# Image-and-text fusion layer: softmax attention, then a block-quantised gated feed-forward

A Trainium2 kernel in raw Bass, and a series of changes to it. Each change is traced through the code, then its result is given.

The kernel projects image-token and text tiles to three head tensors, runs attention over quads of four heads, and ends with a residual and a block-quantised gated feed-forward. `run_steps` drives the tile phases as software pipelines with a lag per stage, and `run_quads` drives attention: the first and last batch are unrolled and the middle ones run in `Fori`. Pool splits keys and values into three bf16 terms and scales the transposed rows into `qs`. PE forms scores and weighted sums in PSUM, ACT takes exponentials, DVE takes maxima and moves data, and SP issues the DMAs. Nothing is scheduled automatically: dependencies across engines, and those within one engine that need it, are kept by semaphore counts, most of which grow by a fixed amount per tile or quad.

## The inputs

The reference program's inputs, by name, type and shape:

~~~text
x: float32 [8, 3, 96, 96]
txt: float32 [8, 512, 256]
L0_tok_W: float32 [256, 768]
L0_tok_b: float32 [256]
L0_tok_cls_token: float32 [1, 1, 256]
L0_tok_pos_embed: float32 [1, 37, 256]
L0_attn_Wq: float32 [256, 256]
L0_attn_bq: float32 [256]
L0_attn_Wk: float32 [256, 256]
L0_attn_bk: float32 [256]
L0_attn_Wv: float32 [256, 256]
L0_attn_bv: float32 [256]
L0_attn_temperature: float32 [16, 1, 1]
L0_ffn_w_gate: float32 [704, 256]
L0_ffn_w_up: float32 [704, 256]
L0_ffn_w_down: float32 [256, 704]
~~~

## The kernel

This version passes the check below. Parts that the changes do not touch are left out, as marked.

~~~python
from collections import namedtuple
from contextlib import ExitStack
import concourse.bass as bass
from concourse import mybir
ALU = mybir.AluOpType
ACT = mybir.ActivationFunctionType
F32 = mybir.dt.float32
BF16 = mybir.dt.bfloat16
U32 = mybir.dt.uint32
AX_X = mybir.AxisListType.X
P = 128
EPS = 1e-5
GRID = 1.5 * 2.0**22
SHRINK = 1.0 + 2.0**-21
BLOCK = 16
EXPONENT = 0x7F800000
Tile = namedtuple("Tile", "i t turn rows parity first_row images")
Quad = namedtuple("Quad", "g u slot turn")
def ready(eng, sem, count):
    if isinstance(count, int) and count <= 0:
        return
    eng.wait_ge(sem, count)
def apart(eng, always):
    eng.wait_ge(always, 1)
def fusion_kernel(nc, x, txt, tok_w, tok_b, tok_cls, tok_pos, wq, bq, wk, bk, wv, bv, temperature,
                  w_gate, w_up, w_down, out):
    B, C, IMG, _ = x.shape
    _, T_TXT, D = txt.shape
    N_TOK = tok_pos.shape[1]
    PATCH = 16
    NPH = IMG // PATCH
    T = N_TOK + T_TXT
    H = temperature.shape[0]
    DH = D // H
    FF = w_gate.shape[0]
    KC_IN = C * PATCH * PATCH // P
    DC = D // P
    FC = (FF + P - 1) // P
    F_LAST = FF - (FC - 1) * P
    IMAGES = 3
    TOK_TILES = (B + IMAGES - 1) // IMAGES
    TXT_PER = T_TXT // P
    TILES = TOK_TILES + B * TXT_PER
    UNROLL = 4
    assert T_TXT % P == 0 and TXT_PER == UNROLL and PATCH * PATCH * C == KC_IN * P
    QH = 4
    QUADS = H // QH
    NQ = B * QUADS
    QR = QH * DH
    CH = T // P
    TAIL = T - CH * P
    TPAD = CH * P + 64
    QPAD = (CH + 1) * P
    TERMS_K = [0, 0, 0, 1, 1, 2]
    TERMS_V = [0, 1, 2, 0, 1, 0]
    NTERM = len(TERMS_K)
    NT = CH * QH + QH // 2
    SLOTS = 3
    PIECES = CH + 1
    assert QUADS == UNROLL and TAIL <= 64 and NT % SLOTS == 0 and NTERM * DH <= P
    qkv_s = nc.dram_tensor("qkv_scratch", [3, B * T, D], F32, kind="Internal").ap()
    split_s = nc.dram_tensor("split_scratch", [2, 3, B * D, T], BF16, kind="Internal").ap()
    attn_s = nc.dram_tensor("attn_scratch", [B * D, T], F32, kind="Internal").ap()
# ... lines 64 to 67 left out
    def tile_at(b, k):
        base = b * UNROLL
        i = TOK_TILES + base + k
        if isinstance(b, int) and i < TOK_TILES:
            images = min(IMAGES, B - IMAGES * i)
            return Tile(i, None, None, images * N_TOK, i % 2, None, range(IMAGES * i, IMAGES * i + images))
        row = (b + k // UNROLL) * T + N_TOK + P * (k % UNROLL)
        return Tile(i, base + k, b * (UNROLL // 2) + k // 2 + 1, P, (TOK_TILES + k) % 2, row, None)
    def tok_images(parity):
        return sum(min(IMAGES, B - IMAGES * i) for i in range(parity, TOK_TILES, 2))
    def run_steps(eng, stages):
        lags = [lag for lag, _ in stages]
        lo, hi = min(lags), max(lags)
        b0 = max(1, -(-max(0, -lo) // UNROLL))
        b1 = (TILES - TOK_TILES - UNROLL - hi) // UNROLL + 1
        b1 = min(b1, B)
        def step(b, k, static):
            for lag, stage in stages:
                if not static or 0 <= TOK_TILES + UNROLL * b + k + lag < TILES:
                    stage(tile_at(b, k + lag))
        for s in range(-hi, TOK_TILES + UNROLL * b0):
            step(0, s - TOK_TILES, True)
        with eng.Fori(b0, b1) as b:
            for k in range(UNROLL):
                step(b, k, False)
        for s in range(TOK_TILES + UNROLL * b1, TILES - lo):
            step(0, s - TOK_TILES, True)
    def run_quads(eng, body):
        def batch(b):
            for u in range(QUADS):
                body(lambda n, u=u: quad_at(b, u + n))
        batch(0)
        with eng.Fori(1, B - 1) as b:
            batch(b)
        batch(B - 1)
    def quad_at(b, k):
        return Quad(b * QUADS + k, k % QUADS, k % 2, b * (QUADS // 2) + k // 2 + 1)
    def number(q):
        return q.g if isinstance(q.g, int) else NQ // 2
    WQ, XQ, HQ, QS = 10, 11, 8, QH + 2
    CONSTS = 5
    REGION = 21600
    with ExitStack() as ctx:
        def sb(name, shape, dt=F32):
            return ctx.enter_context(nc.sbuf_tensor(name, shape, dt))
        def sem(name):
            return ctx.enter_context(nc.semaphore(name))
        ps = ctx.enter_context(nc.psum_tensor("ps", [P, 8 * 512], F32))
        def bank(n, rows, a, b, base=0):
            return ps[base:base + rows, 512 * n + a:512 * n + b]
        ident = sb("ident", [P, P])
        half = sb("minus_half", [P, 1])
        neg_grid = sb("neg_grid", [P, 1])
        hall = sb("h_rows", [P, TILES * D])
        wqkv = sb("wqkv", [P, DC, 3 * D])
        bqkv = sb("bqkv", [P, 3 * D])
        wg_t = sb("wg_t", [P, DC, FF])
        wu_t = sb("wu_t", [P, DC, FF])
        wd_t = sb("wd_t", [P, FC, D])
        stats = sb("stats", [P, 2, 6])
        mv = sb("mean_var", [P, 2, 2])
        veps = sb("var_eps", [P, 2, 1])
        rstd = sb("rstd", [P, 2, 1])
        kstack = sb("k_stack", [NTERM * DH, 2, QH, TPAD], BF16)
        vstack = sb("v_stack", [NTERM * DH, 2, QH, T], BF16)
        qkvh = sb("qkv_heads", [QR, 2, 3, QPAD])
        parts = sb("parts", [QR, 2, 2, 3, T], BF16)
        tempc = sb("temp_cols", [QR, QUADS])
        qt = sb("q_t", [P, 2, PIECES + 1, QR])
        qs = sb("q_scaled", [P, 2, PIECES, QH, 32])
        negmax = sb("neg_max", [P, 2, NT])
        zsum = sb("z_sum", [P, 2, NT])
        rz = sb("z_inv", [P, 2, NT])
        region = sb("region", [P, REGION])
        at = [0]
        def part(*shape, rows=P):
            n = 1
            for s in shape:
                n *= s
            ap = region[0:rows, at[0]:at[0] + n]
            at[0] += n
            assert at[0] <= REGION
            names = "abcde"[:len(shape)]
            if len(shape) > 1:
                ap = ap.rearrange(f"p ({' '.join(names)}) -> p {' '.join(names)}",
                                  **{names[k]: shape[k] for k in range(1, len(shape))})
            return ap
        GP = 88
        GA = FF // GP
# ... lines 157 to 237 left out
        def rows_of(tile, a=0, b=D):
            if isinstance(tile.i, int):
                return hall[0:tile.rows, tile.i * D + a:tile.i * D + b]
            return hall[0:tile.rows, bass.ds(tile.i * D + a, b - a)]
        def image_rows(flat, n):
            return flat[n * T:n * T + N_TOK, :]
        def blocks(ap):
            return ap.rearrange("p (n e) -> p n e", e=BLOCK)
        def spread(ap, rows, n):
            return ap.rearrange("p (n e) -> p n e", e=1).to_broadcast([rows, n, BLOCK])
        def weight_turns(gate, up, down):
            for w in (gate, up):
                for kc in range(DC):
                    for a0 in range(0, GA, 4):
                        yield w[:, kc, a0 * GP:(a0 + 4) * GP], P, 4 * GP
            for kc in range(FC):
                rows = P if kc < FC - 1 else F_LAST
                yield down[0:rows, kc, :], rows, D
        block = ctx.enter_context(nc.Block())
        @block.sync
        def _(sp):
# ... lines 259 to 262 left out
            for k in range(IMAGES):
                r = k * N_TOK
                sp.dma_start(pmap[r:r + N_TOK, :], tok_pos[0, :, :]).then_inc(maps_in, 16)
                sp.dma_start(bmap[r:r + 1, :], tok_cls[0, :, :]).then_inc(maps_in, 16)
                sp.dma_start(bmap[r + 1:r + N_TOK, :], tok_b.partition_broadcast(N_TOK - 1)).then_inc(maps_in, 16)
            sp.dma_start(gate_q, w_gate.rearrange("(a p) k -> p a k", p=GP)).then_inc(gate_in, 16)
            sp.dma_start(up_q, w_up.rearrange("(a p) k -> p a k", p=GP)).then_inc(up_in, 16)
# ... lines 270 to 275 left out
            for j in range(QH):
                sp.dma_start(tempc[j * DH:(j + 1) * DH, :], t_cols[j, :].partition_broadcast(DH),
                             allow_slow_non_contiguous=True).then_inc(temp_in, 16)
            for n in range(B):
                c0 = (TOK_TILES + UNROLL * n) * D
                sp.dma_start(hall[:, c0:c0 + UNROLL * D].rearrange("p (j d) -> p j d", j=UNROLL),
                             txt[n, :, :].rearrange("(j p) d -> p j d", p=P)).then_inc(txt_in, 16)
            def store_qkv(tile):
                sp.wait_ge(a_add, tile.i + 1)
                if tile.t is None:
                    for k, n in enumerate(tile.images):
                        sp.dma_start(qkv_s[:, n * T:n * T + N_TOK, :].rearrange("a r c -> r a c"),
                                     qkv_out[k * N_TOK:(k + 1) * N_TOK, tile.parity, :, :]).then_inc(a_stored_tok[tile.parity], 16)
                else:
                    sp.dma_start(qkv_s[:, bass.ds(tile.first_row, P), :].rearrange("a r c -> r a c"),
                                 qkv_out[:, tile.parity, :, :]).then_inc(a_stored[tile.parity], 16)
            run_steps(sp, [(0, store_qkv)])
            def load_heads(q):
                ready(sp, split_steps, 9 * (q.g - 1))
                ready(sp, q_turned, q.g - 1)
                sp.dma_start(qkvh[:, q.slot, :, 0:T], qkv_heads[:, bass.ds(q.g * QR, QR), :].rearrange("a r t -> r a t"))\
                    .then_inc(heads_in[q.slot], 16)
            def store_split(q):
                sp.wait_ge(split_steps, 9 * (q.g + 1))
                sp.dma_start(split_s[:, :, bass.ds(q.g * QR, QR), :].rearrange("a m r t -> r (a m) t"),
                             parts[:, q.slot, :, :, :].rearrange("r a m t -> r (a m) t")).then_inc(split_out[q.slot], 16)
            def load_stacks(q):
                apart(sp, temp_in)
                sp.wait_ge(split_out[q.slot], 16 * q.turn)
                ready(sp, s_done, NT * (q.g - 1))
                for n, (a, v) in enumerate(zip(TERMS_K, TERMS_V)):
                    for which, stack, m in ((0, kstack, a), (1, vstack, v)):
                        sp.dma_start(stack[n * DH:(n + 1) * DH, q.slot, :, 0:T],
                                     split_s[which, m, bass.ds(q.g * QR, QR), :].rearrange("(j d) t -> d j t", j=QH))\
                            .then_inc(stack_in[q.slot], 16)
            def store_attn(q):
                sp.wait_ge(o_moved, q.g + 1)
                for j in range(QH):
                    sp.dma_start(attn_s[bass.ds(q.g * QR + j * DH, DH), :], ot[32 * j:32 * j + DH, q.slot, :])\
                        .then_inc(o_stored[q.slot], 16)
            for k in range(2):
                sp.wait_ge(a_stored[k], 16 * (TILES - TOK_TILES) // 2)
                sp.wait_ge(a_stored_tok[k], 16 * tok_images(k))
            sp.wait_ge(const_set, CONSTS)
            load_heads(quad_at(0, 0))
            load_heads(quad_at(0, 1))
            store_split(quad_at(0, 0))
            load_stacks(quad_at(0, 0))
            load_heads(quad_at(0, 2))
            def quad(at):
                q = at(0)
                if number(q) < NQ - 1:
                    store_split(at(1))
                    load_stacks(at(1))
                if number(q) > 0:
                    store_attn(at(-1))
                if number(q) + 3 < NQ:
                    load_heads(at(3))
# ... lines 334 to 340 left out
            def load_attn(tile):
                if tile.t is None:
                    return
                if not isinstance(tile.t, int) or tile.t >= 2:
                    sp.wait_ge(h2_done, tile.i - 1)
                sp.dma_start(at_txt[:, tile.parity, :], attn_rows[bass.ds(tile.first_row, P), :])\
                    .then_inc(attn_in[tile.parity], 16)
            def store_out(tile):
                sp.wait_ge(final_done, tile.i + 1)
                if tile.t is None:
                    for k, n in enumerate(tile.images):
                        sp.dma_start(image_rows(out_rows, n), c_out[k * N_TOK:(k + 1) * N_TOK, tile.parity, :])\
                            .then_inc(out_stored_tok[tile.parity], 16)
                else:
                    sp.dma_start(out_rows[bass.ds(tile.first_row, P), :], c_out[:, tile.parity, :])\
                        .then_inc(out_stored[tile.parity], 16)
# ... lines 357 to 361 left out
        def _(pool):
            pool.memset(ident[:, :], 0.0).then_inc(ident_set, 1)
            pool.wait_ge(ident_set, 1)
            pool.affine_select(out=ident[:, :], in_=ident[:, :], compare_op=ALU.not_equal, fill=1.0,
                               base=0, pattern=[[-1, P]], channel_multiplier=1).then_inc(ident_set, 1)
            pool.memset(half[:, :], -0.5).then_inc(const_set, 1)
            pool.memset(xt_tok[:, :, :, 0:1], 0.0).then_inc(const_set, 1)
# ... lines 369 to 371 left out
            pool.wait_ge(const_set, CONSTS)
            def project_rstd(tile):
                pool.wait_ge(a_stat, 3 * (tile.i + 1))
                pool.tensor_tensor(rstd[0:tile.rows, tile.parity, :], veps[0:tile.rows, tile.parity, :],
                                   half[0:tile.rows, :], ALU.pow).then_inc(a_rstd, 1)
            run_steps(pool, [(2, project_rstd)])
            def split_op(q, n):
                s = q.slot
                k, v = qkvh[:, s, 1, 0:T], qkvh[:, s, 2, 0:T]
                kp, vp = parts[:, s, 0, :, :], parts[:, s, 1, :, :]
                base = 9 * q.g
                if n == 1:
                    apart(pool, ident_set)
                    pool.wait_ge(heads_in[s], 16 * q.turn)
                    ready(pool, split_out[s], 16 * (q.turn - 1))
                    ready(pool, split_steps, base)
                    pool.tensor_scalar(kts, k, tempc[:, q.u:q.u + 1], 1.0, ALU.mult, ALU.mult)\
                        .then_inc(split_steps, 1)
                elif n == 2:
                    pool.tensor_scalar(kp[:, 0, :], k, tempc[:, q.u:q.u + 1], 1.0, ALU.mult, ALU.mult)\
                        .then_inc(split_steps, 1)
                elif n == 3:
                    pool.wait_ge(split_steps, base + 2)
                    pool.tensor_tensor(rest, kts, kp[:, 0, :], ALU.subtract).then_inc(split_steps, 1)
                elif n == 4:
                    apart(pool, ident_set)
                    pool.wait_ge(split_steps, base + 3)
                    pool.tensor_scalar(kp[:, 1, :], rest, 1.0, 0.0, ALU.mult, ALU.add).then_inc(split_steps, 1)
                elif n == 5:
                    pool.wait_ge(split_steps, base + 4)
                    pool.tensor_tensor(kp[:, 2, :], rest, kp[:, 1, :], ALU.subtract).then_inc(split_steps, 1)
                elif n == 6:
                    pool.tensor_scalar(vp[:, 0, :], v, 1.0, 0.0, ALU.mult, ALU.add).then_inc(split_steps, 1)
                elif n == 7:
                    pool.wait_ge(split_steps, base + 6)
                    pool.tensor_tensor(rest, v, vp[:, 0, :], ALU.subtract).then_inc(split_steps, 1)
                elif n == 8:
                    apart(pool, ident_set)
                    pool.wait_ge(split_steps, base + 7)
                    pool.tensor_scalar(vp[:, 1, :], rest, 1.0, 0.0, ALU.mult, ALU.add).then_inc(split_steps, 1)
                elif n == 9:
                    pool.wait_ge(split_steps, base + 8)
                    pool.tensor_tensor(vp[:, 2, :], rest, vp[:, 1, :], ALU.subtract).then_inc(split_steps, 1)
            def scale_q(q, c):
                s = q.slot
                pool.wait_ge(q_moved, q.g + 1)
                pool.wait_ge(rz_done, PIECES * q.g + c + 1)
                if c < CH:
                    pool.tensor_tensor(
                        qs[:, s, c, :, 0:DH], qt[:, s, c, :].rearrange("p (j d) -> p j d", j=QH),
                        rz[:, s, QH * c:QH * c + QH].rearrange("p (j d) -> p j d", d=1).to_broadcast([P, QH, DH]),
                        ALU.mult).then_inc(qs_done, 1)
                else:
                    for odd in range(2):
                        lo = 64 * odd
                        pool.wait_ge(qs_done, QS * q.g + CH + odd)
                        q_pair = qt[lo:lo + TAIL, s, c + odd, :].rearrange("p (j o d) -> p j o d", o=2, d=DH)
                        o_pair = qs[lo:lo + TAIL, s, c, :, 0:DH].rearrange("p (j o) d -> p j o d", o=2)
                        pool.tensor_tensor(
                            o_pair[:, :, odd, :], q_pair[:, :, odd, :],
                            rz[lo:lo + TAIL, s, QH * CH:NT].rearrange("p (j d) -> p j d", d=1)
                            .to_broadcast([TAIL, QH // 2, DH]), ALU.mult).then_inc(qs_done, 1)
                    apart(pool, ident_set)
                    pool.wait_ge(qs_done, QS * (q.g + 1))
            pool.wait_ge(temp_in, 16 * QH)
            for k in range(2):
                for n in range(1, 10):
                    split_op(quad_at(0, k), n)
            def quad(at):
                q = at(0)
                more = number(q) + 2 < NQ
                def split(*ns):
                    if more:
                        for n in ns:
                            split_op(at(2), n)
                if number(q) > 0:
# ... lines 448 to 460 left out
            scale_q(quad_at(0, NQ - 1), 4)
            def residual(tile):
                if tile.t is None:
                    pool.wait_ge(attn_in_tok, 16 * B)
                    attn = at_tok[0:tile.rows, tile.i, :]
                else:
                    pool.wait_ge(attn_in[tile.parity], 16 * tile.turn)
                    attn = at_txt[:, tile.parity, :]
                pool.tensor_tensor(rows_of(tile), rows_of(tile), attn, ALU.add).then_inc(h2_done, 1)
            def feed_rstd(tile):
                pool.wait_ge(c_stat, 3 * (tile.i + 1))
                pool.tensor_tensor(rstd[0:tile.rows, tile.parity, :], veps[0:tile.rows, tile.parity, :],
                                   half[0:tile.rows, :], ALU.pow).then_inc(c_rstd, 1)
            def h_normed(tile):
                m, s = tile.rows, tile.parity
                pool.wait_ge(hq_steps, HQ * tile.i + 5)
                pool.tensor_tensor(blocks(h_n[0:m, :]), blocks(h_h[0:m, :]),
                                   spread(h_small[0:m, 1, :], m, FF // BLOCK), ALU.mult).then_inc(h_scaled, 1)
            def h_quantised(tile):
                m, s = tile.rows, tile.parity
                pool.wait_ge(hq_steps, HQ * (tile.i + 1))
                ready(pool, hq_turned, tile.i - 1)
                pool.tensor_tensor(blocks(h_q[0:m, s, :]), blocks(h_t[0:m, :]),
                                   spread(h_sc[0:m, s, :], m, FF // BLOCK), ALU.mult).then_inc(h_quant, 1)
            run_steps(pool, [(0, h_normed), (4, feed_rstd), (5, residual), (0, h_quantised)])
        @block.scalar
        def _(act):
            act.wait_ge(grid_set, 1)
            for kc in range(KC_IN):
                act.wait_ge(x_turned, kc + 1)
                act.wait_ge(const_set, 2)
                for n in range(B):
                    act.activation(
                        xt_tok[:, kc, n, 1:N_TOK].rearrange("p (h w) -> p h w", h=NPH),
                        bank(kc, P, 0, NPH * B * NPH).rearrange("p (w b h) -> p b h w", w=NPH, b=B)[:, n, :, :],
                        ACT.Copy).then_inc(x_moved, 1)
            for k in range(KC_IN // 2):
                act.wait_ge(tokw_turned, k + 1)
                act.activation(wt_tok[:, 2 * k:2 * k + 2, :].rearrange("p a e -> p (a e)"),
                               bank((6 + k) % 8, P, 0, 2 * D), ACT.Copy).then_inc(tokw_moved, 1)
            for n, (dst, rows, cols) in enumerate(weight_turns(wg_t, wu_t, wd_t)):
                act.wait_ge(w_turned, n + 1)
                act.activation(dst, bank(n % 4, rows, 0, cols), ACT.Copy).then_inc(w_moved, 1)
            def move_normed(tile):
                act.wait_ge(a_turned, tile.i + 1)
                ready(act, a_mm, tile.i - 1)
                act.activation(a_xt[:, tile.parity, :, 0:tile.rows],
                               bank(tile.parity, P, 0, DC * P).rearrange("p (a m) -> p a m", a=DC)[:, :, 0:tile.rows],
                               ACT.Copy).then_inc(a_moved, 1)
            run_steps(act, [(1, move_normed)])
            def quad(at):
                q = at(0)
                for n in range(NT):
                    act.wait_ge(max_done, NT * q.g + n + 1)
                    if number(q) > 0:
                        act.wait_ge(av_done, PIECES * (q.g - 1) + n // QH + 1)
                    act.activation(pt[:, n, :], ps[:, 1024 * (n % SLOTS):1024 * (n % SLOTS) + T], ACT.Exp,
                                   bias=negmax[:, q.slot, n:n + 1], accum_out=zsum[:, q.slot, n:n + 1])\
                        .then_inc(exp_done, 1)
            run_quads(act, quad)
            def silu(tile):
                m = tile.rows
                act.wait_ge(gu_done, tile.i + 1)
                ready(act, hq_steps, HQ * (tile.i - 1) + 1)
                act.activation(h_silu[0:m, :], bank(0, m, 0, FF), ACT.Silu).then_inc(silu_done, 1)
            def h_steps_of(tile):
                m = tile.rows
                act.wait_ge(hq_steps, HQ * tile.i + 6)
                act.activation(h_e[0:m, :], h_e[0:m, :], ACT.Relu, bias=neg_grid[0:m, :], scale=GRID)\
                    .then_inc(h_grid, 1)
            def move_xq(tile):
                act.wait_ge(xq_turned, tile.i + 1)
                ready(act, gu_done, tile.i - 1)
                act.activation(c_xt[:, tile.parity, :, 0:tile.rows],
                               bank(4, P, 0, DC * P).rearrange("p (a m) -> p a m", a=DC)[:, :, 0:tile.rows],
                               ACT.Copy).then_inc(xq_moved, 1)
            def move_hq(tile):
                m, s = tile.rows, tile.parity
                act.wait_ge(hq_turned, tile.i + 1)
                ready(act, down_done, tile.i - 1)
                act.activation(c_ht[:, s, 0:FC - 1, 0:m],
                               bank(5, P, 0, (FC - 1) * P).rearrange("p (a m) -> p a m", a=FC - 1)[:, :, 0:m],
                               ACT.Copy).then_inc(hq_moved, 1)
                act.activation(c_ht[0:F_LAST, s, FC - 1, 0:m], bank(5, F_LAST, (FC - 1) * P, (FC - 1) * P + m),
                               ACT.Copy).then_inc(hq_moved, 1)
            run_steps(act, [(-2, move_hq), (1, move_xq), (0, silu), (0, h_steps_of)])
        @block.tensor
        def _(pe):
            pe.wait_ge(ident_set, 2)
            pe.wait_ge(x_ordered, NPH)
            nb = B * NPH
            for kc in range(KC_IN):
# ... lines 553 to 580 left out
            for turn, src in enumerate((gate_q, up_q)):
                pe.wait_ge(wq_steps, WQ * (turn + 1))
                for kc in range(DC):
                    for a0 in range(0, GA, 4):
# ... lines 585 to 600 left out
            def turn_normed(tile):
                m = tile.rows
                pe.wait_ge(a_norm, tile.i + 1)
                ready(pe, a_moved, tile.i - 1)
                for a in range(DC):
                    mm = pe.transpose(bank(tile.parity, P, a * P, a * P + m),
                                      a_xn[0:m, tile.parity, a * P:(a + 1) * P], ident[0:m, 0:m])
                mm.then_inc(a_turned, 1)
            def project_qkv(tile):
                m, first = tile.rows, 2 + 2 * tile.parity
                pe.wait_ge(a_moved, tile.i + 1)
                ready(pe, a_add, tile.i - 1)
                for a in range(DC):
                    for c0, c1 in ((0, 512), (512, 3 * D)):
                        mm = pe.matmul(bank(first, m, c0, c1), a_xt[:, tile.parity, a, 0:m], wqkv[:, a, c0:c1],
                                       start=(a == 0), stop=(a == DC - 1))
                mm.then_inc(a_mm, 1)
            pe.wait_ge(wqkv_in, 48)
            run_steps(pe, [(1, turn_normed), (0, project_qkv)])
            def turn_q(q):
                apart(pe, x_ordered)
                pe.wait_ge(heads_in[q.slot], 16 * q.turn)
                ready(pe, o_moved, q.g - 1)
                s = q.slot
                for c in range(PIECES + 1):
                    t0 = c * P if c < PIECES else CH * P - 64
                    mm = pe.transpose(bank(7, P, P + c * QR, P + (c + 1) * QR), qkvh[:, s, 0, t0:t0 + P],
                                      ident[0:QR, 0:QR])
                mm.then_inc(q_turned, 1)
            def scores(q, n):
                s, slot = q.slot, n % SLOTS
                if n == 0:
                    pe.wait_ge(stack_in[s], 16 * 2 * NTERM * q.turn)
                ready(pe, exp_done, NT * q.g + n - SLOTS + 1)
                if n < CH * QH:
                    tiles = [(n % QH, n // QH * P, P, 0)]
                else:
                    tiles = [(2 * (n - CH * QH) + odd, CH * P, 64, 64 * odd) for odd in range(2)]
                for j, t0, rows, base in tiles:
                    for s0, s1 in ((0, 512), (512, T)):
                        mm = pe.matmul(bank(2 * slot, rows, s0, s1, base), kstack[:, s, j, t0:t0 + rows],
                                       vstack[:, s, j, s0:s1], start=True, stop=True)
                mm.then_inc(s_done, 1)
            def weighted(q, c):
                s = q.slot
                if c == CH:
                    apart(pe, x_ordered)
                pe.wait_ge(qs_done, QS * q.g + (c + 1 if c < CH else QS))
                if c == 0:
                    ready(pe, o_moved, q.g)
                    if number(q) < NQ - 1:
                        pe.wait_ge(q_moved, q.g + 2)
                for s0, s1 in ((0, 512), (512, T)):
                    for j in range(QH):
                        lo, k, n = (0, P, QH * c + j) if c < CH else (64 * (j % 2), TAIL, QH * CH + j // 2)
                        mm = pe.matmul(bank(6, 32, s0, s1, 32 * j), qs[lo:lo + k, s, c, j, :],
                                       pt[lo:lo + k, n, s0:s1], start=(c == 0), stop=(c == CH))
                mm.then_inc(av_done, 1)
            pe.wait_ge(a_add, TILES)
            pe.wait_ge(const_set, CONSTS)
            turn_q(quad_at(0, 0))
            def quad(at):
                q = at(0)
                for n in range(NT):
                    scores(q, n)
                    if n == 3 and number(q) > 0:
                        weighted(at(-1), 3)
                    if n == 6 and number(q) > 0:
                        weighted(at(-1), 4)
                    if n == 9 and number(q) < NQ - 1:
                        turn_q(at(1))
                    if n in (11, 14, 17):
                        weighted(q, (n - 11) // 3)
# ... lines 674 to 676 left out
            def turn_xq(tile):
                m = tile.rows
                pe.wait_ge(xq_steps, XQ * (tile.i + 1))
                ready(pe, xq_moved, tile.i)
                for a in range(DC):
                    mm = pe.transpose(bank(4, P, a * P, a * P + m), c_xq[0:m, tile.parity, a * P:(a + 1) * P],
                                      ident[0:m, 0:m])
                mm.then_inc(xq_turned, 1)
# ... lines 685 to 694 left out
            def turn_hq(tile):
                m = tile.rows
                pe.wait_ge(h_quant, tile.i + 1)
                ready(pe, hq_moved, 2 * tile.i)
                for a in range(FC):
                    k = P if a < FC - 1 else F_LAST
                    mm = pe.transpose(bank(5, k, a * P, a * P + m), h_q[0:m, tile.parity, a * P:a * P + k],
                                      ident[0:m, 0:m])
                mm.then_inc(hq_turned, 1)
            def down(tile):
                m = tile.rows
                pe.wait_ge(hq_moved, 2 * (tile.i + 1))
                ready(pe, final_done, tile.i)
                for a in range(FC):
                    k = P if a < FC - 1 else F_LAST
                    mm = pe.matmul(bank(7, m, 0, D), c_ht[0:k, tile.parity, a, 0:m], wd_t[0:k, a, :],
                                   start=(a == 0), stop=(a == FC - 1))
                mm.then_inc(down_done, 1)
            pe.wait_ge(o_moved, NQ)
            run_steps(pe, [(-2, turn_hq), (1, turn_xq), (0, gate_up), (-2, down)])
        @block.vector
        def _(dve):
            dve.memset(neg_grid[:, :], -GRID).then_inc(grid_set, 1)
            dve.wait_ge(x_in, 16 * B)
            for w in range(NPH):
                dve.tensor_copy(xcol[:, w, :, :, :].rearrange("b c p q -> b (c p) q"),
                                xrow[:, :, :, w * PATCH:(w + 1) * PATCH].rearrange("b c p q -> b (c p) q"))\
                    .then_inc(x_ordered, 1)
            dve.wait_ge(maps_in, 16 * 3 * IMAGES)
            for i in range(TOK_TILES):
                tile = tile_at(0, i - TOK_TILES)
                m = tile.rows
                dve.wait_ge(tok_mm, i + 1)
                dve.tensor_tensor(rows_of(tile), bank(1 + i, m, 0, D), bmap[0:m, :], ALU.add).then_inc(tok_add, 1)
                dve.wait_ge(tok_add, 2 * i + 1)
                dve.tensor_tensor(rows_of(tile), rows_of(tile), pmap[0:m, :], ALU.add).then_inc(tok_add, 1)
            dve.wait_ge(x_turned, KC_IN)
            dve.wait_ge(tokw_turned, KC_IN // 2)
            for k, (w3, rows, arrived) in enumerate(((gate_q, GP, gate_in), (up_q, GP, up_in), (down_q, P, down_in))):
# ... lines 734 to 742 left out
                dve.wait_ge(wq_steps, base + 1)
                dve.tensor_scalar(sc, amax, 1.0 / 6.0, 1e-12, ALU.mult, ALU.max).then_inc(wq_steps, 1)
                dve.wait_ge(wq_steps, base + 2)
                dve.tensor_scalar(amax, sc, SHRINK, None, ALU.mult).then_inc(wq_steps, 1)
                dve.wait_ge(wq_steps, base + 3)
                dve.reciprocal(inv, amax).then_inc(wq_steps, 1)
                dve.wait_ge(wq_steps, base + 4)
                dve.tensor_tensor(blocks(wn), blocks(w), spread(inv, rows, nb), ALU.mult).then_inc(wq_steps, 1)
                dve.wait_ge(wq_steps, base + 5)
                dve.tensor_scalar(we.bitcast(U32), wn.bitcast(U32), EXPONENT, None, ALU.bitwise_and)\
                    .then_inc(wq_steps, 1)
                dve.wait_ge(wq_steps, base + 6)
                dve.tensor_scalar(we, we, 1.0, GRID, ALU.max, ALU.mult).then_inc(wq_steps, 1)
                dve.wait_ge(wq_steps, base + 7)
                dve.tensor_tensor(wt, we, wn, ALU.add).then_inc(wq_steps, 1)
                dve.wait_ge(wq_steps, base + 8)
                dve.tensor_tensor(wt, wt, we, ALU.subtract).then_inc(wq_steps, 1)
                dve.wait_ge(wq_steps, base + 9)
                dve.tensor_tensor(blocks(w), blocks(wt), spread(sc, rows, nb), ALU.mult).then_inc(wq_steps, 1)
            def moments(tile, count):
                m, s = tile.rows, tile.parity
                dve.bn_stats(stats[0:m, s, :], rows_of(tile)).then_inc(count, 1)
                apart(dve, maps_in)
                dve.wait_ge(count, 3 * tile.i + 1)
                dve.bn_aggr(mv[0:m, s, :], stats[0:m, s, :]).then_inc(count, 1)
                dve.wait_ge(count, 3 * tile.i + 2)
                dve.tensor_scalar(veps[0:m, s, :], mv[0:m, s, 1:2], EPS, None, ALU.add).then_inc(count, 1)
            def project_moments(tile):
                if tile.t is not None and isinstance(tile.t, int) and tile.t == 0:
                    dve.wait_ge(txt_in, 16 * B)
                moments(tile, a_stat)
            def project_norm(tile):
                m, s = tile.rows, tile.parity
                dve.wait_ge(a_rstd, tile.i + 1)
                ready(dve, a_turned, tile.i - 1)
                dve.tensor_scalar(a_xn[0:m, s, :], rows_of(tile), mv[0:m, s, 0:1], rstd[0:m, s, :],
                                  ALU.subtract, ALU.mult).then_inc(a_norm, 1)
            def project_add(tile):
                m, s = tile.rows, tile.parity
                dve.wait_ge(a_mm, tile.i + 1)
                if tile.t is None:
                    if tile.i == 2:
                        dve.wait_ge(a_stored_tok[s], 16 * IMAGES)
                else:
                    if isinstance(tile.t, int) and tile.t < 2:
                        dve.wait_ge(a_stored_tok[s], 16 * tok_images(s))
                    else:
                        dve.wait_ge(a_stored[s], 16 * (tile.turn - 1))
                dve.tensor_tensor(qkv_out[0:m, s, :, :].rearrange("p a c -> p (a c)"),
                                  bank(2 + 2 * s, m, 0, 3 * D), bqkv[0:m, :], ALU.add).then_inc(a_add, 1)
            dve.wait_ge(bqkv_in, 48)
            run_steps(dve, [(2, project_moments), (1, project_norm), (0, project_add)])
            def maximum(q, n):
                dve.wait_ge(s_done, NT * q.g + n + 1)
                slot = n % SLOTS
                dve.tensor_reduce(negmax[:, q.slot, n:n + 1], ps[:, 1024 * slot:1024 * slot + T], AX_X, ALU.max,
                                  negate=True).then_inc(max_done, 1)
            def invert(q, c):
                a, b = QH * c, min(QH * c + QH, NT)
                dve.wait_ge(exp_done, NT * q.g + b)
                dve.reciprocal(rz[:, q.slot, a:b], zsum[:, q.slot, a:b]).then_inc(rz_done, 1)
            def move_q(q):
                dve.wait_ge(q_turned, q.g + 1)
                ready(dve, qs_done, QS * (q.g - 1))
                dve.tensor_copy(qt[:, q.slot, :, :].rearrange("p c r -> p (c r)"),
                                bank(7, P, P, P + (PIECES + 1) * QR)).then_inc(q_moved, 1)
            def move_o(q):
                dve.wait_ge(av_done, PIECES * (q.g + 1))
                ready(dve, o_stored[q.slot], 16 * QH * (q.turn - 1))
                dve.tensor_copy(ot[:, q.slot, :], ps[:, 6 * 512:6 * 512 + T]).then_inc(o_moved, 1)
            move_q(quad_at(0, 0))
            def quad(at):
# ... lines 815 to 831 left out
            def feed_moments(tile):
                dve.wait_ge(h2_done, tile.i + 1)
                moments(tile, c_stat)
            def quantise_x(tile):
# ... lines 836 to 845 left out
                dve.wait_ge(xq_steps, base + 2)
                dve.tensor_scalar(sc, amax, 1.0 / 6.0, 1e-12, ALU.mult, ALU.max).then_inc(xq_steps, 1)
                dve.wait_ge(xq_steps, base + 3)
                dve.tensor_scalar(amax, sc, SHRINK, None, ALU.mult).then_inc(xq_steps, 1)
                dve.wait_ge(xq_steps, base + 4)
                dve.reciprocal(inv, amax).then_inc(xq_steps, 1)
                dve.wait_ge(xq_steps, base + 5)
                dve.tensor_tensor(blocks(n_), blocks(xn), spread(inv, m, nb), ALU.mult).then_inc(xq_steps, 1)
                dve.wait_ge(xq_steps, base + 6)
                dve.tensor_scalar(e_.bitcast(U32), n_.bitcast(U32), EXPONENT, None, ALU.bitwise_and)\
                    .then_inc(xq_steps, 1)
                dve.wait_ge(xq_steps, base + 7)
                dve.tensor_scalar(e_, e_, 1.0, GRID, ALU.max, ALU.mult).then_inc(xq_steps, 1)
                dve.wait_ge(xq_steps, base + 8)
                dve.tensor_tensor(t_, e_, n_, ALU.add).then_inc(xq_steps, 1)
                dve.wait_ge(xq_steps, base + 9)
                dve.tensor_tensor(t_, t_, e_, ALU.subtract).then_inc(xq_steps, 1)
                dve.wait_ge(xq_steps, base + 10)
                ready(dve, xq_turned, tile.i - 1)
                dve.tensor_tensor(blocks(c_xq[0:m, s, :]), blocks(t_), spread(sc, m, nb), ALU.mult)\
                    .then_inc(xq_steps, 1)
            def product(tile):
                m, s, base = tile.rows, tile.parity, HQ * tile.i
                dve.wait_ge(silu_done, tile.i + 1)
                dve.tensor_tensor(h_h[0:m, :], bank(2, m, 0, FF), h_silu[0:m, :], ALU.mult).then_inc(hq_steps, 1)
                dve.wait_ge(hq_steps, base + 1)
                dve.tensor_reduce(h_small[0:m, 0, :], blocks(h_h[0:m, :]), AX_X, ALU.max,
# ... lines 873 to 877 left out
                dve.wait_ge(hq_steps, base + 3)
                dve.tensor_scalar(h_small[0:m, 0, :], h_sc[0:m, s, :], SHRINK, None, ALU.mult).then_inc(hq_steps, 1)
                dve.wait_ge(hq_steps, base + 4)
                dve.reciprocal(h_small[0:m, 1, :], h_small[0:m, 0, :]).then_inc(hq_steps, 1)
            def h_exponent(tile):
                m = tile.rows
                dve.wait_ge(h_scaled, tile.i + 1)
                dve.tensor_scalar(h_e[0:m, :].bitcast(U32), h_n[0:m, :].bitcast(U32), EXPONENT, None,
                                  ALU.bitwise_and).then_inc(hq_steps, 1)
            def h_round(tile):
                m, base = tile.rows, HQ * tile.i
                dve.wait_ge(h_grid, tile.i + 1)
                ready(dve, h_quant, tile.i)
                dve.scalar_tensor_tensor(h_t[0:m, :], h_e[0:m, :], GRID, h_n[0:m, :], ALU.add, ALU.add)\
                    .then_inc(hq_steps, 1)
                dve.wait_ge(hq_steps, base + 7)
                dve.scalar_tensor_tensor(h_t[0:m, :], h_e[0:m, :], GRID, h_t[0:m, :], ALU.add, ALU.subtract,
                                         reverse1=True).then_inc(hq_steps, 1)
            def final(tile):
# ... lines 897 to 903 left out
                else:
                    dve.wait_ge(out_stored[s], 16 * (tile.turn - 1))
                dve.tensor_tensor(c_out[0:m, s, :], bank(7, m, 0, D), rows_of(tile), ALU.add).then_inc(final_done, 1)
            run_steps(dve, [(4, feed_moments), (0, product), (3, quantise_x), (0, h_exponent), (-2, final),
                            (0, h_round)])
_INS = ["x", "txt", "L0_tok_W", "L0_tok_b", "L0_tok_cls_token", "L0_tok_pos_embed", "L0_attn_Wq", "L0_attn_bq",
        "L0_attn_Wk", "L0_attn_bk", "L0_attn_Wv", "L0_attn_bv", "L0_attn_temperature", "L0_ffn_w_gate",
        "L0_ffn_w_up", "L0_ffn_w_down"]
def kernel(**inputs):
# ... lines 913 to 918 left out
    for name in _INS:
        a = _np.ascontiguousarray(inputs[name])
        arrays[f"in_{name}_dram"] = a
        args.append(nc.dram_tensor(f"in_{name}_dram", a.shape, _mybir.dt.from_np(a.dtype), kind="ExternalInput").ap())
    n, t, d = inputs["txt"].shape
    shape = (n, inputs["L0_tok_pos_embed"].shape[1] + t, d)
    args.append(nc.dram_tensor("out_0_dram", shape, _mybir.dt.float32, kind="ExternalOutput").ap())
# ... lines 926 to 929 left out
~~~

## The check

Each version is built for the chip and then run in the instruction-level simulator with its race detector on. The run must end, and the outputs must be finite and agree with the reference within bounds. A version can fail by a data race (a PSUM bank conflict among them), a semaphore race, a deadlock, NaN or inf, wrong values, a read of memory that it has not written, or a refusal by the build. The simulator fills memory that was never written with NaN and refuses most reads of bytes that still belong to an earlier tile.

## Change 1, to the kernel above

~~~diff
--- before.py
+++ after.py
@@ -20,8 +20,6 @@
     if isinstance(count, int) and count <= 0:
         return
     eng.wait_ge(sem, count)
-def apart(eng, always):
-    eng.wait_ge(always, 1)
 def fusion_kernel(nc, x, txt, tok_w, tok_b, tok_cls, tok_pos, wq, bq, wk, bk, wv, bv, temperature,
                   w_gate, w_up, w_down, out):
     B, C, IMG, _ = x.shape
@@ -300,7 +298,6 @@
                 sp.dma_start(split_s[:, :, bass.ds(q.g * QR, QR), :].rearrange("a m r t -> r (a m) t"),
                              parts[:, q.slot, :, :, :].rearrange("r a m t -> r (a m) t")).then_inc(split_out[q.slot], 16)
             def load_stacks(q):
-                apart(sp, temp_in)
                 sp.wait_ge(split_out[q.slot], 16 * q.turn)
                 ready(sp, s_done, NT * (q.g - 1))
                 for n, (a, v) in enumerate(zip(TERMS_K, TERMS_V)):
@@ -381,32 +378,29 @@
                 kp, vp = parts[:, s, 0, :, :], parts[:, s, 1, :, :]
                 base = 9 * q.g
                 if n == 1:
-                    apart(pool, ident_set)
                     pool.wait_ge(heads_in[s], 16 * q.turn)
                     ready(pool, split_out[s], 16 * (q.turn - 1))
                     ready(pool, split_steps, base)
-                    pool.tensor_scalar(kts, k, tempc[:, q.u:q.u + 1], 1.0, ALU.mult, ALU.mult)\
+                    pool.tensor_scalar(kts[:, :], k, tempc[:, q.u:q.u + 1], 1.0, ALU.mult, ALU.mult)\
                         .then_inc(split_steps, 1)
                 elif n == 2:
                     pool.tensor_scalar(kp[:, 0, :], k, tempc[:, q.u:q.u + 1], 1.0, ALU.mult, ALU.mult)\
                         .then_inc(split_steps, 1)
                 elif n == 3:
                     pool.wait_ge(split_steps, base + 2)
-                    pool.tensor_tensor(rest, kts, kp[:, 0, :], ALU.subtract).then_inc(split_steps, 1)
+                    pool.tensor_tensor(rest[:, :], kts[:, :], kp[:, 0, :], ALU.subtract).then_inc(split_steps, 1)
                 elif n == 4:
-                    apart(pool, ident_set)
                     pool.wait_ge(split_steps, base + 3)
-                    pool.tensor_scalar(kp[:, 1, :], rest, 1.0, 0.0, ALU.mult, ALU.add).then_inc(split_steps, 1)
+                    pool.tensor_scalar(kp[:, 1, :], rest[:, :], 1.0, 0.0, ALU.mult, ALU.add).then_inc(split_steps, 1)
                 elif n == 5:
                     pool.wait_ge(split_steps, base + 4)
-                    pool.tensor_tensor(kp[:, 2, :], rest, kp[:, 1, :], ALU.subtract).then_inc(split_steps, 1)
+                    pool.tensor_tensor(kp[:, 2, :], rest[:, :], kp[:, 1, :], ALU.subtract).then_inc(split_steps, 1)
                 elif n == 6:
                     pool.tensor_scalar(vp[:, 0, :], v, 1.0, 0.0, ALU.mult, ALU.add).then_inc(split_steps, 1)
                 elif n == 7:
                     pool.wait_ge(split_steps, base + 6)
                     pool.tensor_tensor(rest, v, vp[:, 0, :], ALU.subtract).then_inc(split_steps, 1)
                 elif n == 8:
-                    apart(pool, ident_set)
                     pool.wait_ge(split_steps, base + 7)
                     pool.tensor_scalar(vp[:, 1, :], rest, 1.0, 0.0, ALU.mult, ALU.add).then_inc(split_steps, 1)
                 elif n == 9:
@@ -431,7 +425,6 @@
                             o_pair[:, :, odd, :], q_pair[:, :, odd, :],
                             rz[lo:lo + TAIL, s, QH * CH:NT].rearrange("p (j d) -> p j d", d=1)
                             .to_broadcast([TAIL, QH // 2, DH]), ALU.mult).then_inc(qs_done, 1)
-                    apart(pool, ident_set)
                     pool.wait_ge(qs_done, QS * (q.g + 1))
             pool.wait_ge(temp_in, 16 * QH)
             for k in range(2):
@@ -618,7 +611,6 @@
             pe.wait_ge(wqkv_in, 48)
             run_steps(pe, [(1, turn_normed), (0, project_qkv)])
             def turn_q(q):
-                apart(pe, x_ordered)
                 pe.wait_ge(heads_in[q.slot], 16 * q.turn)
                 ready(pe, o_moved, q.g - 1)
                 s = q.slot
@@ -643,8 +635,6 @@
                 mm.then_inc(s_done, 1)
             def weighted(q, c):
                 s = q.slot
-                if c == CH:
-                    apart(pe, x_ordered)
                 pe.wait_ge(qs_done, QS * q.g + (c + 1 if c < CH else QS))
                 if c == 0:
                     ready(pe, o_moved, q.g)
@@ -762,7 +752,6 @@
             def moments(tile, count):
                 m, s = tile.rows, tile.parity
                 dve.bn_stats(stats[0:m, s, :], rows_of(tile)).then_inc(count, 1)
-                apart(dve, maps_in)
                 dve.wait_ge(count, 3 * tile.i + 1)
                 dve.bn_aggr(mv[0:m, s, :], stats[0:m, s, :]).then_inc(count, 1)
                 dve.wait_ge(count, 3 * tile.i + 2)
~~~

The change deletes `apart` and all its calls, leaving the waits that followed them, and writes `kts` and `rest` as `kts[:, :]` and `rest[:, :]` in steps 1 to 5 of `split_op`. Two things are to be checked: whether each remaining wait still orders its reader by itself, as `bn_aggr` after `bn_stats` in `moments`, and whether `kts[:, :]` and `rest[:, :]` name the same bytes as `kts` and `rest`.

`moments` puts `.then_inc(count, 1)` on three DVE instructions per tile, so earlier tiles supply `3 * tile.i`. When `dve.wait_ge(count, 3 * tile.i + 1)` is reached, exactly that many have been issued, so the count needs this tile's `bn_stats` to be complete. `scale_q` raises `qs_done` 4 + 2 = 6 = `QS` times per quad, which `weighted` counts. Each `heads_in` and `split_out` turn is one DMA of 16.

The deleted waits were already met: Pool passes `pool.wait_ge(ident_set, 1)`, PE `pe.wait_ge(x_ordered, NPH)` and DVE `dve.wait_ge(maps_in, 16 * 3 * IMAGES)` earlier. On SP, `split_out` follows split steps that stand behind `pool.wait_ge(temp_in, 16 * QH)`. Each remaining wait therefore orders its reader alone.

Step 1 writes `kts` from `k`, which is `qkvh[:, s, 1, 0:T]`: two axes, `QR` by `T`. A full slice of both axes keeps the start, rows and columns. Steps 3 to 5 keep `base + 2`, `base + 3` and `base + 4`, and step 7 reuses `rest` only after `base + 6`. The same bytes are touched in the same order.

Verdict: it passes the check.

Result: the version passed the check.

## Change 2, on top of change 1

~~~diff
--- before.py
+++ after.py
@@ -20,6 +20,14 @@
     if isinstance(count, int) and count <= 0:
         return
     eng.wait_ge(sem, count)
+def wait_apart(eng, sem, count, always):
+    if isinstance(count, int):
+        ready(eng, sem, count)
+        return
+    with eng.register() as value:
+        eng.reg_mov(value, count)
+        eng.wait_ge(always, 1)
+        eng.wait_ge(sem, value)
 def fusion_kernel(nc, x, txt, tok_w, tok_b, tok_cls, tok_pos, wq, bq, wk, bk, wv, bv, temperature,
                   w_gate, w_up, w_down, out):
     B, C, IMG, _ = x.shape
@@ -298,7 +306,7 @@
                 sp.dma_start(split_s[:, :, bass.ds(q.g * QR, QR), :].rearrange("a m r t -> r (a m) t"),
                              parts[:, q.slot, :, :, :].rearrange("r a m t -> r (a m) t")).then_inc(split_out[q.slot], 16)
             def load_stacks(q):
-                sp.wait_ge(split_out[q.slot], 16 * q.turn)
+                wait_apart(sp, split_out[q.slot], 16 * q.turn, temp_in)
                 ready(sp, s_done, NT * (q.g - 1))
                 for n, (a, v) in enumerate(zip(TERMS_K, TERMS_V)):
                     for which, stack, m in ((0, kstack, a), (1, vstack, v)):
@@ -378,30 +386,30 @@
                 kp, vp = parts[:, s, 0, :, :], parts[:, s, 1, :, :]
                 base = 9 * q.g
                 if n == 1:
-                    pool.wait_ge(heads_in[s], 16 * q.turn)
+                    wait_apart(pool, heads_in[s], 16 * q.turn, ident_set)
                     ready(pool, split_out[s], 16 * (q.turn - 1))
                     ready(pool, split_steps, base)
-                    pool.tensor_scalar(kts[:, :], k, tempc[:, q.u:q.u + 1], 1.0, ALU.mult, ALU.mult)\
+                    pool.tensor_scalar(kts, k, tempc[:, q.u:q.u + 1], 1.0, ALU.mult, ALU.mult)\
                         .then_inc(split_steps, 1)
                 elif n == 2:
                     pool.tensor_scalar(kp[:, 0, :], k, tempc[:, q.u:q.u + 1], 1.0, ALU.mult, ALU.mult)\
                         .then_inc(split_steps, 1)
                 elif n == 3:
                     pool.wait_ge(split_steps, base + 2)
-                    pool.tensor_tensor(rest[:, :], kts[:, :], kp[:, 0, :], ALU.subtract).then_inc(split_steps, 1)
+                    pool.tensor_tensor(rest, kts, kp[:, 0, :], ALU.subtract).then_inc(split_steps, 1)
                 elif n == 4:
-                    pool.wait_ge(split_steps, base + 3)
-                    pool.tensor_scalar(kp[:, 1, :], rest[:, :], 1.0, 0.0, ALU.mult, ALU.add).then_inc(split_steps, 1)
+                    wait_apart(pool, split_steps, base + 3, ident_set)
+                    pool.tensor_scalar(kp[:, 1, :], rest, 1.0, 0.0, ALU.mult, ALU.add).then_inc(split_steps, 1)
                 elif n == 5:
                     pool.wait_ge(split_steps, base + 4)
-                    pool.tensor_tensor(kp[:, 2, :], rest[:, :], kp[:, 1, :], ALU.subtract).then_inc(split_steps, 1)
+                    pool.tensor_tensor(kp[:, 2, :], rest, kp[:, 1, :], ALU.subtract).then_inc(split_steps, 1)
                 elif n == 6:
                     pool.tensor_scalar(vp[:, 0, :], v, 1.0, 0.0, ALU.mult, ALU.add).then_inc(split_steps, 1)
                 elif n == 7:
                     pool.wait_ge(split_steps, base + 6)
                     pool.tensor_tensor(rest, v, vp[:, 0, :], ALU.subtract).then_inc(split_steps, 1)
                 elif n == 8:
-                    pool.wait_ge(split_steps, base + 7)
+                    wait_apart(pool, split_steps, base + 7, ident_set)
                     pool.tensor_scalar(vp[:, 1, :], rest, 1.0, 0.0, ALU.mult, ALU.add).then_inc(split_steps, 1)
                 elif n == 9:
                     pool.wait_ge(split_steps, base + 8)
@@ -425,7 +433,7 @@
                             o_pair[:, :, odd, :], q_pair[:, :, odd, :],
                             rz[lo:lo + TAIL, s, QH * CH:NT].rearrange("p (j d) -> p j d", d=1)
                             .to_broadcast([TAIL, QH // 2, DH]), ALU.mult).then_inc(qs_done, 1)
-                    pool.wait_ge(qs_done, QS * (q.g + 1))
+                    wait_apart(pool, qs_done, QS * (q.g + 1), ident_set)
             pool.wait_ge(temp_in, 16 * QH)
             for k in range(2):
                 for n in range(1, 10):
@@ -611,7 +619,7 @@
             pe.wait_ge(wqkv_in, 48)
             run_steps(pe, [(1, turn_normed), (0, project_qkv)])
             def turn_q(q):
-                pe.wait_ge(heads_in[q.slot], 16 * q.turn)
+                wait_apart(pe, heads_in[q.slot], 16 * q.turn, x_ordered)
                 ready(pe, o_moved, q.g - 1)
                 s = q.slot
                 for c in range(PIECES + 1):
@@ -635,7 +643,8 @@
                 mm.then_inc(s_done, 1)
             def weighted(q, c):
                 s = q.slot
-                pe.wait_ge(qs_done, QS * q.g + (c + 1 if c < CH else QS))
+                if c == CH:
+                    wait_apart(pe, qs_done, QS * q.g + (c + 1 if c < CH else QS), x_ordered)
                 if c == 0:
                     ready(pe, o_moved, q.g)
                     if number(q) < NQ - 1:
@@ -752,7 +761,7 @@
             def moments(tile, count):
                 m, s = tile.rows, tile.parity
                 dve.bn_stats(stats[0:m, s, :], rows_of(tile)).then_inc(count, 1)
-                dve.wait_ge(count, 3 * tile.i + 1)
+                wait_apart(dve, count, 3 * tile.i + 1, maps_in)
                 dve.bn_aggr(mv[0:m, s, :], stats[0:m, s, :]).then_inc(count, 1)
                 dve.wait_ge(count, 3 * tile.i + 2)
                 dve.tensor_scalar(veps[0:m, s, :], mv[0:m, s, 1:2], EPS, None, ALU.add).then_inc(count, 1)
~~~

The change adds `wait_apart`, which moves a runtime count into a register and waits on an `always` semaphore before the real one, uses it at eight waits, and drops the explicit slices of `kts` and `rest`. Two things are to be checked: whether `eng.register()` and `reg_mov` build and give each wait its intended count, and whether `weighted` reads `qs` for every `c` only after `scale_q` wrote it.

In `batch(0)`, `b` is the int 0, so every count of quad 0 is an int. `wait_apart` hands it to `ready` and no register takes part there. The targets in `load_stacks`, `split_op` and `turn_q` are unchanged, so the first place does not decide.

For c below 4, Pool's `scale_q(q, c)` writes `qs[:, s, c, :, 0:DH]` and raises `qs_done`; PE's `weighted(q, c)` reads `qs[lo:lo + k, s, c, j, :]`. The `qs_done` wait now stands under `if c == CH:`, which is c = 4 only. Take quad 0, c = 0, issued after `scores(q, 11)`. `ready(pe, o_moved, q.g)` has count 0 and emits nothing. `pe.wait_ge(q_moved, q.g + 2)` waits for DVE's second `move_q`, whose own `qs_done` target is `QS * 0`, also nothing.

The scores wait on `exp_done`, raised by ACT after DVE maxima, and on `stack_in`, which reaches no Pool work later than the split steps. No path leads from Pool's first multiplication to this matmul. PE can read `qs` before that multiplication writes it, on a chip as well: a data race.

Verdict: it fails with a data race.

Result: the version failed with a data race.

~~~text
RaceCondition: Single-core race (core 0)
READ(q_scaled) without proper synchronization with prior op WRITE(q_scaled) which is Pool instruction #69, but this READ is only synchronized with Pool instructions through #56.
Prior Instruction I-1006 :  PL TensorTensor wait:S[rz_done]>=1 out=[dt.float32@q_scaled_set:[[1280, 128], [32, 4], [1, 16]]] in=[dt.float32@q_t_set:[[768, 128], [1, 64]], dt.float32@z_inv_set:[[36, 128], [1, 4], [0, 16]]] op=AluOpType.mult  update:S[qs_done]++1
Current Instruction I-3470 :  PE Matmult wait:S[q_moved]>=2 out=[dt.float32@ps_set+3072:[[4096, 32], [1, 512]]] in=[dt.float32@region_set:[[21600, 128], [1, 512]], dt.float32@q_scaled_set:[[1280, 128], [1, 32]]] start_tensor_calc=True stop_tensor_calc=False tile_size=(128, 32) tile_position=(0, 0) 
~~~

## Change 3, on top of change 1

This one passes the check and is taken as given; later changes start from it.

~~~diff
--- before.py
+++ after.py
@@ -381,20 +381,20 @@
                     pool.wait_ge(heads_in[s], 16 * q.turn)
                     ready(pool, split_out[s], 16 * (q.turn - 1))
                     ready(pool, split_steps, base)
-                    pool.tensor_scalar(kts[:, :], k, tempc[:, q.u:q.u + 1], 1.0, ALU.mult, ALU.mult)\
+                    pool.tensor_scalar(kts, k, tempc[:, q.u:q.u + 1], 1.0, ALU.mult, ALU.mult)\
                         .then_inc(split_steps, 1)
                 elif n == 2:
                     pool.tensor_scalar(kp[:, 0, :], k, tempc[:, q.u:q.u + 1], 1.0, ALU.mult, ALU.mult)\
                         .then_inc(split_steps, 1)
                 elif n == 3:
                     pool.wait_ge(split_steps, base + 2)
-                    pool.tensor_tensor(rest[:, :], kts[:, :], kp[:, 0, :], ALU.subtract).then_inc(split_steps, 1)
+                    pool.tensor_tensor(rest, kts, kp[:, 0, :], ALU.subtract).then_inc(split_steps, 1)
                 elif n == 4:
                     pool.wait_ge(split_steps, base + 3)
-                    pool.tensor_scalar(kp[:, 1, :], rest[:, :], 1.0, 0.0, ALU.mult, ALU.add).then_inc(split_steps, 1)
+                    pool.tensor_scalar(kp[:, 1, :], rest, 1.0, 0.0, ALU.mult, ALU.add).then_inc(split_steps, 1)
                 elif n == 5:
                     pool.wait_ge(split_steps, base + 4)
-                    pool.tensor_tensor(kp[:, 2, :], rest[:, :], kp[:, 1, :], ALU.subtract).then_inc(split_steps, 1)
+                    pool.tensor_tensor(kp[:, 2, :], rest, kp[:, 1, :], ALU.subtract).then_inc(split_steps, 1)
                 elif n == 6:
                     pool.tensor_scalar(vp[:, 0, :], v, 1.0, 0.0, ALU.mult, ALU.add).then_inc(split_steps, 1)
                 elif n == 7:
@@ -475,7 +475,7 @@
                 ready(pool, hq_turned, tile.i - 1)
                 pool.tensor_tensor(blocks(h_q[0:m, s, :]), blocks(h_t[0:m, :]),
                                    spread(h_sc[0:m, s, :], m, FF // BLOCK), ALU.mult).then_inc(h_quant, 1)
-            run_steps(pool, [(0, h_normed), (4, feed_rstd), (5, residual), (0, h_quantised)])
+            run_steps(pool, [(5, residual), (0, h_normed), (4, feed_rstd), (0, h_quantised)])
         @block.scalar
         def _(act):
             act.wait_ge(grid_set, 1)
~~~

## Change 4, on top of change 3

~~~diff
--- before.py
+++ after.py
@@ -1,5 +1,6 @@
 from collections import namedtuple
 from contextlib import ExitStack
+from itertools import count
 import concourse.bass as bass
 from concourse import mybir
 ALU = mybir.AluOpType
@@ -14,12 +15,25 @@
 SHRINK = 1.0 + 2.0**-21
 BLOCK = 16
 EXPONENT = 0x7F800000
+NUMBERS = count(1)
 Tile = namedtuple("Tile", "i t turn rows parity first_row images")
 Quad = namedtuple("Quad", "g u slot turn")
-def ready(eng, sem, count):
-    if isinstance(count, int) and count <= 0:
+def ready(eng, sem, target):
+    if isinstance(target, int) and target <= 0:
         return
-    eng.wait_ge(sem, count)
+    eng.wait_ge(sem, target)
+def wait_apart(eng, always, *waits):
+    if all(isinstance(target, int) for _, target in waits):
+        for sem, target in waits:
+            ready(eng, sem, target)
+        return
+    with ExitStack() as registers:
+        values = [registers.enter_context(eng.register(f"awaited{next(NUMBERS)}")) for _ in waits]
+        for value, (_, target) in zip(values, waits):
+            eng.reg_mov(value, target)
+        eng.wait_ge(always, 1)
+        for value, (sem, _) in zip(values, waits):
+            eng.wait_ge(sem, value)
 def fusion_kernel(nc, x, txt, tok_w, tok_b, tok_cls, tok_pos, wq, bq, wk, bk, wv, bv, temperature,
                   w_gate, w_up, w_down, out):
     B, C, IMG, _ = x.shape
@@ -298,15 +312,14 @@
                 sp.dma_start(split_s[:, :, bass.ds(q.g * QR, QR), :].rearrange("a m r t -> r (a m) t"),
                              parts[:, q.slot, :, :, :].rearrange("r a m t -> r (a m) t")).then_inc(split_out[q.slot], 16)
             def load_stacks(q):
-                sp.wait_ge(split_out[q.slot], 16 * q.turn)
-                ready(sp, s_done, NT * (q.g - 1))
+                wait_apart(sp, temp_in, (split_out[q.slot], 16 * q.turn), (s_done, NT * (q.g - 1)))
                 for n, (a, v) in enumerate(zip(TERMS_K, TERMS_V)):
                     for which, stack, m in ((0, kstack, a), (1, vstack, v)):
                         sp.dma_start(stack[n * DH:(n + 1) * DH, q.slot, :, 0:T],
                                      split_s[which, m, bass.ds(q.g * QR, QR), :].rearrange("(j d) t -> d j t", j=QH))\
                             .then_inc(stack_in[q.slot], 16)
             def store_attn(q):
-                sp.wait_ge(o_moved, q.g + 1)
+                wait_apart(sp, temp_in, (o_moved, q.g + 1))
                 for j in range(QH):
                     sp.dma_start(attn_s[bass.ds(q.g * QR + j * DH, DH), :], ot[32 * j:32 * j + DH, q.slot, :])\
                         .then_inc(o_stored[q.slot], 16)
@@ -378,9 +391,8 @@
                 kp, vp = parts[:, s, 0, :, :], parts[:, s, 1, :, :]
                 base = 9 * q.g
                 if n == 1:
-                    pool.wait_ge(heads_in[s], 16 * q.turn)
-                    ready(pool, split_out[s], 16 * (q.turn - 1))
-                    ready(pool, split_steps, base)
+                    wait_apart(pool, ident_set, (heads_in[s], 16 * q.turn), (split_out[s], 16 * (q.turn - 1)),
+                               (split_steps, base))
                     pool.tensor_scalar(kts, k, tempc[:, q.u:q.u + 1], 1.0, ALU.mult, ALU.mult)\
                         .then_inc(split_steps, 1)
                 elif n == 2:
@@ -390,7 +402,7 @@
                     pool.wait_ge(split_steps, base + 2)
                     pool.tensor_tensor(rest, kts, kp[:, 0, :], ALU.subtract).then_inc(split_steps, 1)
                 elif n == 4:
-                    pool.wait_ge(split_steps, base + 3)
+                    wait_apart(pool, ident_set, (split_steps, base + 3))
                     pool.tensor_scalar(kp[:, 1, :], rest, 1.0, 0.0, ALU.mult, ALU.add).then_inc(split_steps, 1)
                 elif n == 5:
                     pool.wait_ge(split_steps, base + 4)
@@ -401,7 +413,7 @@
                     pool.wait_ge(split_steps, base + 6)
                     pool.tensor_tensor(rest, v, vp[:, 0, :], ALU.subtract).then_inc(split_steps, 1)
                 elif n == 8:
-                    pool.wait_ge(split_steps, base + 7)
+                    wait_apart(pool, ident_set, (split_steps, base + 7))
                     pool.tensor_scalar(vp[:, 1, :], rest, 1.0, 0.0, ALU.mult, ALU.add).then_inc(split_steps, 1)
                 elif n == 9:
                     pool.wait_ge(split_steps, base + 8)
@@ -475,7 +487,7 @@
                 ready(pool, hq_turned, tile.i - 1)
                 pool.tensor_tensor(blocks(h_q[0:m, s, :]), blocks(h_t[0:m, :]),
                                    spread(h_sc[0:m, s, :], m, FF // BLOCK), ALU.mult).then_inc(h_quant, 1)
-            run_steps(pool, [(5, residual), (0, h_normed), (4, feed_rstd), (0, h_quantised)])
+            run_steps(pool, [(0, h_normed), (4, feed_rstd), (5, residual), (0, h_quantised)])
         @block.scalar
         def _(act):
             act.wait_ge(grid_set, 1)
@@ -611,8 +623,7 @@
             pe.wait_ge(wqkv_in, 48)
             run_steps(pe, [(1, turn_normed), (0, project_qkv)])
             def turn_q(q):
-                pe.wait_ge(heads_in[q.slot], 16 * q.turn)
-                ready(pe, o_moved, q.g - 1)
+                wait_apart(pe, x_ordered, (heads_in[q.slot], 16 * q.turn), (o_moved, q.g - 1))
                 s = q.slot
                 for c in range(PIECES + 1):
                     t0 = c * P if c < PIECES else CH * P - 64
@@ -635,7 +646,10 @@
                 mm.then_inc(s_done, 1)
             def weighted(q, c):
                 s = q.slot
-                pe.wait_ge(qs_done, QS * q.g + (c + 1 if c < CH else QS))
+                if c == CH:
+                    wait_apart(pe, x_ordered, (qs_done, QS * (q.g + 1)))
+                else:
+                    pe.wait_ge(qs_done, QS * q.g + c + 1)
                 if c == 0:
                     ready(pe, o_moved, q.g)
                     if number(q) < NQ - 1:
@@ -752,7 +766,7 @@
             def moments(tile, count):
                 m, s = tile.rows, tile.parity
                 dve.bn_stats(stats[0:m, s, :], rows_of(tile)).then_inc(count, 1)
-                dve.wait_ge(count, 3 * tile.i + 1)
+                wait_apart(dve, maps_in, (count, 3 * tile.i + 1))
                 dve.bn_aggr(mv[0:m, s, :], stats[0:m, s, :]).then_inc(count, 1)
                 dve.wait_ge(count, 3 * tile.i + 2)
                 dve.tensor_scalar(veps[0:m, s, :], mv[0:m, s, 1:2], EPS, None, ALU.add).then_inc(count, 1)
~~~

The change adds a `wait_apart` that loads runtime counts into named registers, waits on an `always` semaphore and then on the real ones, uses it at eight places, and moves `residual` behind `feed_rstd`. Two things are to be checked: whether `reg_mov` before each `wait_ge` yields the current iteration's count, and whether the registers live at once on each engine fit with those of `Fori`.

With int targets, as in `batch(0)` and `batch(B - 1)`, `wait_apart` only calls `ready`. Inside `Fori` each call enters fresh registers, and `eng.reg_mov(value, target)` is emitted in the loop body on the engine that waits, ahead of `eng.wait_ge(sem, value)`. It runs again each trip with that trip's `b`. Targets keep their values: `weighted` asks 6(g + 1) at c = 4 and 6g + c + 1 otherwise. In `moments`, the parameter `count` is still the semaphore. The `always` counts come from SP's own `tempc` loads or from waits passed at each engine's start, so none blocks.

The largest call, `split_op` step 1, holds three registers; `load_stacks` and `turn_q` hold two, the others one. Each is written and last read within its own call, so unrolling does not accumulate them beside the loop counter.

In the last pool loop, `h_normed(s)` needs `product(s)`, and `feed_rstd(s+4)` needs `feed_moments(s+4)`, hence `residual(s+4)` from the preceding step. Neither needs `residual(s+5)`, which now follows them.

Verdict: it passes the check.

Result: the version passed the check.
